# Causal masking of the exponentiated attention blocks moved from TensorE to GpSimd, and semaphores allocated and cleared per stage

A Trainium2 kernel in raw Bass, reviewed for correctness before it was run.

## The reference

~~~python
import numpy as np
import jax
import jax.numpy as jnp
def _softmax(x, axis=-1):
    return jax.nn.softmax(x, axis=axis)
def _gelu(x):
    return jax.nn.gelu(x, approximate=True)
def _silu(x):
    return jax.nn.silu(x)
def _sigmoid(x):
    return jax.nn.sigmoid(x)
def _layernorm(x, axis=-1, eps=1e-05):
    m = jnp.mean(x, axis=axis, keepdims=True)
    v = jnp.var(x, axis=axis, keepdims=True)
    return (x - m) / jnp.sqrt(v + eps)
def _scatter_add(tgt, idx, src, axis=0):
    return tgt.at[idx].add(src)
def _segment_sum(src, seg, n):
    return jax.ops.segment_sum(src, seg, n)
kernel_name = 'mk_sandwich_d2_jaxref_r8_f72051'
def setup_inputs(seed: int=0):
    np.random.seed(seed)
    _w = jnp.asarray
    def _L0_attn_setup():
        import jax, jax.numpy as jnp
        import numpy as np
        import math
        D_MODEL = 256
        NUM_HEADS = 16
        HEAD_DIM = D_MODEL // NUM_HEADS
        key = jax.random.key(seed)
        k_x, k_wqkv, k_bqkv, k_wo, k_bo = jax.random.split(key, 5)
        B, S = (2, 256)
        scale = 1.0 / math.sqrt(D_MODEL)
        return {'x': jax.random.normal(k_x, (B, S, D_MODEL), dtype=jnp.float32), 'w_qkv': jax.random.normal(k_wqkv, (3 * D_MODEL, D_MODEL), dtype=jnp.float32) * scale, 'b_qkv': jax.random.normal(k_bqkv, (3 * D_MODEL,), dtype=jnp.float32) * 0.01, 'w_out': jax.random.normal(k_wo, (D_MODEL, D_MODEL), dtype=jnp.float32) * scale, 'b_out': jax.random.normal(k_bo, (D_MODEL,), dtype=jnp.float32) * 0.01}
    _L0_attn_in = _L0_attn_setup()
    def _L0_ffn_setup():
        import jax, jax.numpy as jnp
        import numpy as np
        E, H, I, TOPK = (16, 256, 176, 4)
        B, S = (2, 128)
        key = jax.random.key(seed)
        ks = jax.random.split(key, 6)
        hidden_states = jax.random.normal(ks[0], (B, S, H), dtype=jnp.float32)
        topk_idx = jax.random.randint(ks[1], (B, S, TOPK), 0, E)
        topk_weight = jax.random.uniform(ks[2], (B, S, TOPK), dtype=jnp.float32) / TOPK
        gate_weight = jax.random.normal(ks[3], (E, I, H), dtype=jnp.float32) * (1.0 / np.sqrt(H))
        up_weight = jax.random.normal(ks[4], (E, I, H), dtype=jnp.float32) * (1.0 / np.sqrt(H))
        down_weight = jax.random.normal(ks[5], (E, H, I), dtype=jnp.float32) * (1.0 / np.sqrt(I))
        return {'hidden_states': hidden_states, 'topk_idx': topk_idx, 'topk_weight': topk_weight, 'gate_weight': gate_weight, 'up_weight': up_weight, 'down_weight': down_weight}
    _L0_ffn_in = _L0_ffn_setup()
    def _L1_attn_setup():
        import math
        import jax, jax.numpy as jnp
        import numpy as np
        def _alibi_slopes(n):
            def pow2_slopes(n):
                start = 2.0 ** (-2.0 ** (-(math.log2(n) - 3)))
                return [start * start ** i for i in range(n)]
            if math.log2(n).is_integer():
                return pow2_slopes(n)
            cp2 = 2 ** math.floor(math.log2(n))
            return pow2_slopes(cp2) + _alibi_slopes(2 * cp2)[0::2][:n - cp2]
        NUM_HEADS = 16
        key = jax.random.key(seed)
        ks = jax.random.split(key, 5)
        B, S, H = (2, 256, 256)
        return {'hidden_states': jax.random.normal(ks[0], (B, S, H), jnp.float32), 'w_qkv': jax.random.normal(ks[1], (H, 3 * H), jnp.float32) * H ** (-0.5), 'b_qkv': jax.random.normal(ks[2], (3 * H,), jnp.float32) * 0.02, 'w_proj': jax.random.normal(ks[3], (H, H), jnp.float32) * H ** (-0.5), 'b_proj': jax.random.normal(ks[4], (H,), jnp.float32) * 0.02}
    _L1_attn_in = _L1_attn_setup()
    def _L1_ffn_setup():
        import jax, jax.numpy as jnp
        import numpy as np
        def binarize_weight(w):
            alpha = jnp.mean(jnp.abs(w), axis=tuple(range(1, w.ndim)), keepdims=True)
            bw = jnp.where(w >= 0, 1.0, -1.0) * alpha
            return jax.lax.stop_gradient(bw - w) + w
        key = jax.random.key(seed)
        k1, k2, k3 = jax.random.split(key, 3)
        in_features, out_features = (256, 256)
        x = jax.random.normal(k1, (8, 256, in_features), dtype=jnp.float32)
        std = np.sqrt(2.0 / out_features).astype(np.float32)
        weight = jax.random.normal(k2, (out_features, in_features), dtype=jnp.float32) * std
        bias = jax.random.normal(k3, (out_features,), dtype=jnp.float32) * 0.01
        return {'x': x, 'weight': weight, 'bias': bias}
    _L1_ffn_in = _L1_ffn_setup()
    _d = {'L0_attn_x': _L0_attn_in['x'], 'L0_attn_w_qkv': _L0_attn_in['w_qkv'], 'L0_attn_b_qkv': _L0_attn_in['b_qkv'], 'L0_attn_w_out': _L0_attn_in['w_out'], 'L0_attn_b_out': _L0_attn_in['b_out'], 'L0_ffn_topk_idx': _L0_ffn_in['topk_idx'], 'L0_ffn_topk_weight': _L0_ffn_in['topk_weight'], 'L0_ffn_gate_weight': _L0_ffn_in['gate_weight'], 'L0_ffn_up_weight': _L0_ffn_in['up_weight'], 'L0_ffn_down_weight': _L0_ffn_in['down_weight'], 'L1_attn_w_qkv': _L1_attn_in['w_qkv'], 'L1_attn_b_qkv': _L1_attn_in['b_qkv'], 'L1_attn_w_proj': _L1_attn_in['w_proj'], 'L1_attn_b_proj': _L1_attn_in['b_proj'], 'L1_ffn_weight': _L1_ffn_in['weight'], 'L1_ffn_bias': _L1_ffn_in['bias']}
    _x0 = _d['L0_attn_x']
    _d['L0_attn_x'] = jax.random.normal(jax.random.fold_in(jax.random.key(seed), 1), (4, 1024, 256), dtype=_x0.dtype)
    del _x0
    return _d
def reference(L0_attn_x, L0_attn_w_qkv, L0_attn_b_qkv, L0_attn_w_out, L0_attn_b_out, L0_ffn_topk_idx, L0_ffn_topk_weight, L0_ffn_gate_weight, L0_ffn_up_weight, L0_ffn_down_weight, L1_attn_w_qkv, L1_attn_b_qkv, L1_attn_w_proj, L1_attn_b_proj, L1_ffn_weight, L1_ffn_bias):
    def _L0_attn_ref(x, w_qkv, b_qkv, w_out, b_out):
        import jax, jax.numpy as jnp
        import numpy as np
        import math
        D_MODEL = 256
        NUM_HEADS = 16
        HEAD_DIM = D_MODEL // NUM_HEADS
        B, S, D = x.shape
        H, Hd = (NUM_HEADS, HEAD_DIM)
        qkv = jnp.einsum('bsd,ed->bse', x, w_qkv) + b_qkv
        qkv = qkv.reshape(B, S, 3, H, Hd)
        q = jnp.transpose(qkv[:, :, 0], (0, 2, 1, 3))
        k = jnp.transpose(qkv[:, :, 1], (0, 2, 1, 3))
        v = jnp.transpose(qkv[:, :, 2], (0, 2, 1, 3))
        scores = jnp.einsum('bhqd,bhkd->bhqk', q, k) / math.sqrt(Hd)
        causal = jnp.triu(jnp.full((S, S), -jnp.inf, dtype=scores.dtype), k=1)
        scores = scores + causal[None, None]
        attn = jax.nn.softmax(scores, axis=-1)
        out = jnp.einsum('bhqk,bhkd->bhqd', attn, v)
        out = jnp.transpose(out, (0, 2, 1, 3)).reshape(B, S, D)
        return jnp.einsum('bsd,ed->bse', out, w_out) + b_out
    def _L0_ffn_ref(hidden_states, topk_idx, topk_weight, gate_weight, up_weight, down_weight):
        import jax, jax.numpy as jnp
        import numpy as np
        E, H, I, TOPK = (16, 256, 176, 4)
        B, S = (2, 128)
        b, s, h = hidden_states.shape
        n_tokens = b * s
        topk = topk_idx.shape[-1]
        x = hidden_states.reshape(n_tokens, h)
        flat_expert = topk_idx.reshape(-1)
        flat_weight = topk_weight.reshape(-1).astype(hidden_states.dtype)
        perm = jnp.argsort(flat_expert)
        tok = jnp.repeat(jnp.arange(n_tokens), topk)[perm]
        xs = x[tok]
        group_sizes = jnp.bincount(flat_expert, length=E).astype(jnp.int32)
        gate = jax.lax.ragged_dot(xs, jnp.swapaxes(gate_weight, 1, 2), group_sizes)
        up = jax.lax.ragged_dot(xs, jnp.swapaxes(up_weight, 1, 2), group_sizes)
        h_act = jax.nn.silu(gate) * up
        down = jax.lax.ragged_dot(h_act, jnp.swapaxes(down_weight, 1, 2), group_sizes)
        w_sorted = flat_weight[perm]
        out = jnp.zeros((n_tokens, h), hidden_states.dtype).at[tok].add(down * w_sorted[:, None])
        return out.reshape(b, s, h)
    def _L1_attn_ref(hidden_states, w_qkv, b_qkv, w_proj, b_proj):
        import math
        import jax, jax.numpy as jnp
        import numpy as np
        def _alibi_slopes(n):
            def pow2_slopes(n):
                start = 2.0 ** (-2.0 ** (-(math.log2(n) - 3)))
                return [start * start ** i for i in range(n)]
            if math.log2(n).is_integer():
                return pow2_slopes(n)
            cp2 = 2 ** math.floor(math.log2(n))
            return pow2_slopes(cp2) + _alibi_slopes(2 * cp2)[0::2][:n - cp2]
        NUM_HEADS = 16
        B, S, H = hidden_states.shape
        nh = NUM_HEADS
        hd = H // nh
        scale = 1.0 / hd
        qkv = hidden_states @ w_qkv + b_qkv
        q, k, v = jnp.split(qkv, 3, axis=-1)
        q = q.reshape(B, S, nh, hd)
        k = k.reshape(B, S, nh, hd)
        v = v.reshape(B, S, nh, hd)
        scores = jnp.einsum('bqhd,bkhd->bhqk', q, k) * scale
        slopes = jnp.asarray(_alibi_slopes(nh), dtype=scores.dtype)
        pos = jnp.arange(S)
        rel = (pos[None, :] - pos[:, None]).astype(scores.dtype)
        bias = slopes[:, None, None] * rel[None, :, :]
        causal = pos[None, :] <= pos[:, None]
        scores = jnp.where(causal[None, None], scores + bias[None], jnp.finfo(scores.dtype).min)
        attn = jax.nn.softmax(scores, axis=-1)
        out = jnp.einsum('bhqk,bkhd->bqhd', attn, v).reshape(B, S, H)
        return out @ w_proj + b_proj
    def _L1_ffn_ref(x, weight, bias):
        import jax, jax.numpy as jnp
        import numpy as np
        def binarize_weight(w):
            alpha = jnp.mean(jnp.abs(w), axis=tuple(range(1, w.ndim)), keepdims=True)
            bw = jnp.where(w >= 0, 1.0, -1.0) * alpha
            return jax.lax.stop_gradient(bw - w) + w
        bw = binarize_weight(weight)
        return jnp.einsum('bsi,oi->bso', x, bw) + bias
    x = L0_attn_x
    x = x + _layernorm(_L0_attn_ref(_layernorm(x, axis=-1), L0_attn_w_qkv, L0_attn_b_qkv, L0_attn_w_out, L0_attn_b_out), axis=-1)
    x = x + _layernorm(_L0_ffn_ref(_layernorm(x, axis=-1), L0_ffn_topk_idx, L0_ffn_topk_weight, L0_ffn_gate_weight, L0_ffn_up_weight, L0_ffn_down_weight), axis=-1)
    x = x + _layernorm(_L1_attn_ref(_layernorm(x, axis=-1), L1_attn_w_qkv, L1_attn_b_qkv, L1_attn_w_proj, L1_attn_b_proj), axis=-1)
    x = x + _layernorm(_L1_ffn_ref(_layernorm(x, axis=-1), L1_ffn_weight, L1_ffn_bias), axis=-1)
    return x
_drawn_inputs = setup_inputs
def setup_inputs(seed=0):
    import zlib
    import numpy as np
    out = dict(_drawn_inputs(seed))
    spreads = {}
    factors = {'L1_ffn_bias': 8.0}
    for name, (base, spread) in spreads.items():
        noise = np.random.default_rng([zlib.crc32(name.encode()), seed]).standard_normal(out[name].shape)
        drawn = base * np.exp(spread * noise) if base else spread * noise
        out[name] = jnp.asarray(drawn.astype(out[name].dtype))
    for name, factor in factors.items():
        out[name] = (out[name] * factor).astype(out[name].dtype)
    return out
~~~

## The kernel before

This version passed the check below.

Parts that the change does not touch are left out, as marked.

~~~python
from contextlib import ExitStack
import numpy as np
import concourse.bass as bass
from concourse import mybir
F32 = mybir.dt.float32
BF16 = mybir.dt.bfloat16
I32 = mybir.dt.int32
ALU = mybir.AluOpType
ACT = mybir.ActivationFunctionType
AX_X = mybir.AxisListType.X
P = 128
B, S, D = 4, 1024, 256
NH, HD = 16, 16
DC = D // P
NT = B * S // P
TB = S // P
NG = 4
GH = NH // NG
VW = P // GH
C = 512
NE, FI, TOPK = 16, 176, 4
FC = FI // 2
MT_TILES = 2
EPS = 1e-5
MASKED = -1e30
PARTS = 3
QK_ROWS = 6 * HD
POS_ROWS = 12
MAX_ROWS = PARTS
K_MAX = QK_ROWS + POS_ROWS
K_EXP = K_MAX + MAX_ROWS
Q_RUNS = [(0, 0, 3), (3, 0, 2), (5, 0, 1)]
K_RUNS = [(0, 0), (1, 0), (2, 0), (3, 1), (4, 1), (5, 2)]
LOADS = len(Q_RUNS) + len(K_RUNS) + 3
SLOTS = 4
LEAD = 11
GROUPS = B * NG
DEPTH = 3
PROBS = 4
FREE = 1
def maximum_units():
    units = []
    for cls in (0, 1):
        for n in range(1, 5):
            per = 4 // n if n < 3 else 1
            for h in range(0, GH, per):
                units.append((cls, list(range(h, h + per)), 4 * cls + n - 1, cls * C, n * P))
    for qb in range(4, 8):
        for h in range(GH):
            units.append((2, [h], qb, 0, C))
    return units
MAX_UNITS = maximum_units()
BLOCKS = [(kb, qc) for kb in range(TB) for qc in range(kb * P // C, S // C)]
ORDER = ("EEEMMEEMEMEEMEMEVEEEMMEEMEMEMEMEEMVEEEMMEMVEEEMMEMVEEEMMEMV"
         "EEEMMEMVEEEMMEMMVEEEMMEMVEEEMVEMMMVMMVMMV")
def attention_steps():
    ahead = []
    for g in range(GROUPS + 2):
        units = [("M", g, i) for i in range(len(MAX_UNITS))]
        ahead += units[:3] + [("T", g - 1)] + units[3:] + [("F", g)]
    per_group = len(MAX_UNITS) + 2
    assert ORDER.count("M") == per_group
    def real(steps):
        return [s for s in steps if 0 <= s[1] < GROUPS]
    at = per_group + LEAD
    before, groups = real(ahead[:at]), []
    for g in range(GROUPS):
        own = {"E": iter([("E", g, n, h) for n in range(len(BLOCKS)) for h in range(GH)]),
               "V": iter([("V", g, n) for n in range(len(BLOCKS))]),
               "M": iter(ahead[at:at + per_group])}
        at += per_group
        steps = []
        for kind in ORDER:
            steps.append(next(own[kind]))
            if kind == "V" and BLOCKS[steps[-1][2]] in ((3, 0), (7, 1)):
                steps.append(("O", g, BLOCKS[steps[-1][2]][1]))
        assert all(next(i, None) is None for i in own.values())
        groups.append(real(steps))
    return before, groups
def relative(groups, it):
    return [(s[0], s[1] - NG * it, *s[2:]) for group in groups[NG * it:NG * (it + 1)] for s in group]
BEFORE, STEPS = attention_steps()
BODY = relative(STEPS, 0)
LAST = relative(STEPS, B - 1)
assert BODY == relative(STEPS, 1) == relative(STEPS, B - 2)
def banks(steps):
    return sum(s[0] in "MT" for s in steps)
def sandwich(nc, io, out):
    with ExitStack() as ctx:
        def sb(name, shape, dt=F32):
            return ctx.enter_context(nc.sbuf_tensor(name, shape, dt))
        def sem(name):
            return ctx.enter_context(nc.semaphore(name))
        q_dram = nc.dram_tensor("q_parts", [B, NG, PARTS, HD, GH, S], BF16).ap()
        k_dram = nc.dram_tensor("k_parts", [B, NG, PARTS, HD, GH, S], BF16).ap()
        v_dram = nc.dram_tensor("values", [B, NG, P, TB, P], F32).ap()
        o_dram = nc.dram_tensor("heads", [B, NG, P, S], F32).ap()
        i_dram = nc.dram_tensor("inverses", [B * NH, S], F32).ap()
        x = sb("x", [P, NT, D])
        w_qkv = sb("w_qkv", [P, 2, DC, 3 * D])
        b_qk = sb("b_qk", [P, 2, 4])
        b_v = sb("b_v", [P, 2, D])
        w_out = sb("w_out", [P, 2, DC, D])
        b_out = sb("b_out", [P, 2, D])
        ident = sb("ident", [P, P])
        ident_b = sb("ident_b", [P, P], BF16)
        mask_exp = sb("mask_exp", [P, P], BF16)
        mask_max = sb("mask_max", [P, P], BF16)
        eps = sb("eps", [P, 1])
        stats = sb("stats", [P, 2, 4, 6])
        moments = sb("moments", [P, 2, 4, 2])
        rstd = sb("rstd", [P, 2, 4])
        shift = sb("shift", [P, 2, 4])
        norm = sb("norm", [P, 2, 4, D])
        normT = sb("normT", [P, 2, DC * C])
        psum = ctx.enter_context(nc.psum_tensor("psum", [P, 8, C], F32))
        big = psum[:, 0:4, :].rearrange("p (u h) c -> p u (h c)", u=2)
        ring, accs = psum[:, 4:6, :], psum[:, 6:8, :]
        loaded = sem("loaded")
        scaled = sem("scaled")
        with nc.Block() as block:
            loads = [(x[:], io["x"].rearrange("(t p) d -> p t d", p=P)),
                     (w_qkv[:], io["w_qkv"]), (b_qk[:], io["b_qk"]), (b_v[:], io["b_v"]),
                     (w_out[:], io["w_out"]), (b_out[:], io["b_out"]),
                     (ident[:], io["ident"]), (ident_b[:], io["ident_b"]), (mask_exp[:], io["mask_exp"]),
                     (mask_max[:], io["mask_max"])]
            @block.sync
            def _(sp):
                for dst, src in loads:
                    sp.dma_start(dst, src).then_inc(loaded, 16)
                sp.wait_ge(loaded, 16 * len(loads))
            @block.vector
            def _(dve):
                nc.vector.memset(eps[:], EPS).then_inc(scaled, 1)
                dve.wait_ge(loaded, 16 * len(loads))
                for layer in range(2):
                    nc.vector.tensor_scalar(b_qk[:, layer, 0:2], b_qk[:, layer, 0:2], (0.25, 0.0625)[layer], None,
                                            ALU.mult).then_inc(scaled, 1)
        for layer in range(2):
            project_qkv(nc, sem, layer, dict(
                x=x, w_qkv=w_qkv, b_qk=b_qk, b_v=b_v, ident=ident, eps=eps, stats=stats, moments=moments, rstd=rstd,
                norm=norm, normT=normT, big=big, ring=ring, accs=accs,
                q_dram=q_dram, k_dram=k_dram, v_dram=v_dram))
            attend(nc, sem, layer, dict(
                ident_b=ident_b, mask_exp=mask_exp, mask_max=mask_max, psum=psum,
                q_dram=q_dram, k_dram=k_dram, v_dram=v_dram, o_dram=o_dram, pos_q=io["pos_q"], pos_k=io["pos_k"]))
            project_out(nc, sem, layer, dict(
                x=x, w_out=w_out, b_out=b_out, eps=eps, stats=stats, moments=moments, rstd=rstd, shift=shift, norm=norm, big=big, o_dram=o_dram, i_dram=i_dram))
            if layer == 0:
                experts(nc, sem, io, dict(
                    x=x, ident=ident, eps=eps, stats=stats, moments=moments, rstd=rstd, shift=shift, norm=norm, normT=normT,
                    big=big, ring=ring, accs=accs))
        linear(nc, sem, io, out, dict(
            x=x, ident=ident, eps=eps, stats=stats, moments=moments, rstd=rstd, shift=shift, norm=norm, normT=normT,
            big=big, ring=ring))
def project_qkv(nc, sem, layer, t):
    x, norm, normT = t["x"], t["norm"], t["normT"]
    stats, moments, rstd = t["stats"], t["moments"], t["rstd"]
    big, ring, accs = t["big"], t["ring"], t["accs"]
    scale = (0.25, 0.0625)[layer]
    n = f"p{layer}_"
    stats_done = sem(n + "stats_done")
    stats_seen = sem(n + "stats_seen")
    moments_done = sem(n + "moments_done")
    std_done = sem(n + "std_done")
    rstd_done = sem(n + "rstd_done")
    norm_done = sem(n + "norm_done")
    transposed = sem(n + "transposed")
# ... lines 169 to 177 left out
    ones_set = sem(n + "ones_set")
    stores = 4 * 2 + NG
    with (nc.sbuf_tensor(n + "qk32", [P, 4, C], F32) as qk32,
          nc.sbuf_tensor(n + "parts", [P, 2, 4, PARTS, C], BF16) as parts,
          nc.sbuf_tensor(n + "values", [P, 2, 4, NG, P], F32) as values,
          nc.Block() as block):
        @block.gpsimd
        def _(pool):
            nc.gpsimd.memset(values[:], 1.0).then_inc(ones_set, 1)
        @block.sync
        def _(sp):
# ... lines 189 to 254 left out
        def _(act):
            act.sem_inc(normT_done, FREE)
            act.sem_inc(qk_left, FREE)
            with act.Fori(0, B) as b:
# ... lines 259 to 266 left out
                for u in range(2):
                    k = 2 * b + u
                    act.wait_ge(stored[u], FREE + 16 * stores * b)
                    for m in range(4):
                        act.wait_ge(qk_made, 4 * k + m + 1)
                        act.wait_ge(low_done, FREE + 4 * k)
                        for dst in (qk32[:, m, :], parts[:, u, m, 0, :]):
                            nc.scalar.activation(dst, ring[:, m % 2, :], ACT.Identity,
                                                 bias=t["b_qk"][:, layer, m:m + 1],
                                                 scale=scale if m < 2 else 1.0).then_inc(qk_left, 1)
        @block.tensor
        def _(pe):
            pe.sem_inc(transposed, FREE)
            pe.sem_inc(v_made, FREE)
            with pe.Fori(0, B) as b:
                for u in range(2):
# ... lines 283 to 285 left out
                    for s in range(4):
                        for c in range(DC):
                            last = nc.tensor.transpose(big[:, u, c * C + s * P:c * C + (s + 1) * P],
                                                       norm[:, u, s, c * P:(c + 1) * P], t["ident"][:])
                    last.then_inc(transposed, 1)
                for u in range(2):
                    k = 2 * b + u
                    pe.wait_ge(normT_done, FREE + k + 1)
                    for m in range(4):
# ... lines 295 to 298 left out
                        for c in range(DC):
                            last = nc.tensor.matmul(ring[:, m % 2, :],
                                                    t["w_qkv"][:, layer, c, m * P:(m + 1) * P],
                                                    normT[:, u, c * C:(c + 1) * C], start=c == 0, stop=c == DC - 1)
                        last.then_inc(qk_made, 1)
                    for s in range(4):
                        if s % 2 == 0:
# ... lines 306 to 311 left out
                        if s % 2:
                            last.then_inc(v_made, 1)
def attend(nc, sem, layer, t):
    scores, ring, accs = t["psum"][:, 0:DEPTH, :], t["psum"][:, DEPTH:2 * DEPTH, :], t["psum"][:, 6:8, :]
    n = f"a{layer}_"
    with ExitStack() as ctx:
        def sb(name, shape, dt=F32):
            return ctx.enter_context(nc.sbuf_tensor(n + name, shape, dt))
        qT = sb("qT", [P, SLOTS, GH, S], BF16)
        kT = sb("kT", [P, SLOTS, GH, S], BF16)
        val = sb("val", [P, SLOTS, TB, P])
        prob = sb("prob", [P, PROBS, GH, C])
        tops = sb("tops", [P, SLOTS, 3, 4, GH])
        rest = sb("rest", [P, SLOTS, 2 * 4 * GH])
        topp = sb("topp", [P, SLOTS, PARTS, GH, 8], BF16)
        topT = sb("topT", [PARTS * GH * 8, SLOTS, P], BF16)
        heads = sb("heads", [P, 2, C])
        arrived = [sem(n + f"arrived{i}") for i in range(SLOTS)]
# ... lines 330 to 332 left out
        scores_made = sem(n + "scores_made")
        scores_free = sem(n + "scores_free")
        prob_used = sem(n + "prob_used")
        heads_left = sem(n + "heads_left")
        top_merged = sem(n + "top_merged")
        top_high = sem(n + "top_high")
        top_rest = sem(n + "top_rest")
        top_mid = sem(n + "top_mid")
        top_low = sem(n + "top_low")
        stored = [sem(n + f"stored{i}") for i in range(2)]
        def loop(eng, run):
            run(BEFORE, 0, 0)
            with eng.Fori(0, B - 1) as it:
                run(BODY, it, banks(BEFORE))
            run(LAST, B - 1, banks(BEFORE))
        n_blocks = len(BLOCKS)
        def where(g):
            return g % SLOTS, g // SLOTS
        with nc.Block() as block:
            @block.sync
            def _(sp):
                def load(it, g):
                    s, more = where(g)
                    b = bass.ds(it + more, 1)
                    for block0, part, count in Q_RUNS:
                        sp.dma_start(qT[block0 * HD:(block0 + count) * HD, s],
                                     t["q_dram"][b, s, part:part + count].rearrange("b a r j t -> (b a r) j t"))\
                            .then_inc(arrived[s], 16)
                    for block0, part in K_RUNS:
                        sp.dma_start(kT[block0 * HD:(block0 + 1) * HD, s],
                                     t["k_dram"][b, s, part].rearrange("b r j t -> (b r) j t"))\
                            .then_inc(arrived[s], 16)
                    sp.dma_start(qT[QK_ROWS:K_MAX, s], t["pos_q"][layer, s]).then_inc(arrived[s], 16)
                    sp.dma_start(kT[QK_ROWS:K_EXP, s], t["pos_k"][layer, s]).then_inc(arrived[s], 16)
                    sp.dma_start(val[:, s], t["v_dram"][b, s].rearrange("b p k c -> (b p) k c"))\
                        .then_inc(arrived[s], 16)
                def run(steps, it, first):
                    r = 0
                    for step in steps:
                        g = step[1]
                        s, more = where(g)
                        if step[0] in "MT":
                            made = first + r + it * banks(BODY)
                            r += 1
                        if step[0] == "T":
                            sp.wait_ge(ring_free, DEPTH + made + 1)
                            for part in range(PARTS):
                                rows = slice(part * GH * 8, (part + 1) * GH * 8)
                                sp.dma_start(qT[K_MAX + part:K_MAX + part + 1, s],
                                             topT[rows, s, :]).then_inc(toprows[s], 16)
                        if step[0] == "O":
                            qc = step[2]
                            sp.wait_ge(heads_left, 2 + 2 * (NG * it + g) + qc + 1)
                            dst = t["o_dram"][bass.ds(it, 1), g, :, qc * C:(qc + 1) * C]
                            sp.dma_start(dst.rearrange("b r t -> (b r) t"), heads[:, qc, :])\
                                .then_inc(stored[qc], 16)
                            if qc and steps is not LAST:
                                sp.wait_ge(prob_used, PROBS + n_blocks * (NG * it + g + 1))
                                load(it, g + SLOTS)
                for i in range(SLOTS):
# ... lines 393 to 398 left out
                for qc in range(2):
                    sp.wait_ge(stored[qc], FREE + 16 * GROUPS)
            @block.tensor
            def _(pe):
                pe.sem_inc(prob_used, PROBS)
                def run(steps, it, first):
                    r = 0
                    for step in steps:
                        g = step[1]
                        s, more = where(g)
                        G = NG * it + g
# ... lines 410 to 413 left out
                        if step[0] == "M":
                            cls, hs, qb, k0, keys = MAX_UNITS[step[2]]
                            if step[2] == 0:
                                pe.wait_ge(arrived[s], 16 * LOADS * (it + more + 1))
                            pe.wait_ge(ring_free, made + 1)
                            for i, h in enumerate(hs):
                                cols = ring[:, bank, i * keys:(i + 1) * keys]
                                last = nc.tensor.matmul(cols, qT[0:K_MAX, s, h, qb * P:(qb + 1) * P],
                                                        kT[0:K_MAX, s, h, k0:k0 + keys],
                                                        start=i == 0, stop=cls == 2, skip_group_check=True)
                                if cls < 2:
                                    last = nc.tensor.matmul(cols[:, keys - P:keys], t["ident_b"][:], t["mask_max"][:],
                                                            start=False, stop=True, skip_group_check=True)
                            last.then_inc(ring_made, 1)
                        if step[0] == "T":
                            pe.wait_ge(top_low, G + 1)
                            pe.wait_ge(ring_free, made + 1)
                            nc.tensor.transpose(ring[:, bank, 0:P // 2].bitcast(BF16)[0:PARTS * GH * 8, :],
                                                topp[:, s].rearrange("p a h q -> p (a h q)"), t["ident_b"][:])\
                                .then_inc(ring_made, 1)
                        if step[0] == "E":
                            _, _, n, h = step
                            kb, qc = BLOCKS[n]
                            e = GH * (n_blocks * G + n) + h
                            slot = (GH * (n_blocks * g + n) + h) % DEPTH
                            if n == 0 and h == 0:
                                pe.wait_ge(toprows[s], FREE + 16 * PARTS * (it + more + 1))
                            pe.wait_ge(scores_free, e + 1)
                            q0, q1 = max(kb * P, qc * C), (qc + 1) * C
                            diagonal = kb * P >= qc * C
                            last = nc.tensor.matmul(scores[:, slot, 0:q1 - q0],
                                                    kT[0:K_EXP, s, h, kb * P:(kb + 1) * P],
                                                    qT[0:K_EXP, s, h, q0:q1],
                                                    start=True, stop=not diagonal, skip_group_check=True)
                            if diagonal:
                                last = nc.tensor.matmul(scores[:, slot, 0:P], t["ident_b"][:], t["mask_exp"][:],
                                                        start=False, stop=True, skip_group_check=True)
                            last.then_inc(scores_made, 1)
                        if step[0] == "V":
                            n = step[2]
                            kb, qc = BLOCKS[n]
                            v = n_blocks * G + n
                            pe.wait_ge(scores_free, DEPTH + GH * (v + 1))
                            if kb == 0:
                                pe.wait_ge(heads_left, 2 * G + qc + 1)
                            q0, q1 = max(kb * P, qc * C), (qc + 1) * C
                            for h in range(GH):
                                last = nc.tensor.matmul(accs[h * VW:(h + 1) * VW, qc, q0 - qc * C:C],
                                                        val[:, s, kb, h * VW:(h + 1) * VW],
                                                        prob[:, n % PROBS, h, 0:q1 - q0],
                                                        start=kb == 0, stop=kb == 4 * qc + 3,
                                                        skip_group_check=True)
                            last.then_inc(prob_used, 1)
                loop(pe, run)
            @block.scalar
            def _(act):
                act.sem_inc(scores_free, DEPTH)
                act.sem_inc(heads_left, 2)
                def run(steps, it, _):
                    for step in steps:
                        G = NG * it + step[1]
                        if step[0] == "E":
                            _, _, n, h = step
                            kb, qc = BLOCKS[n]
                            e = GH * (n_blocks * G + n) + h
                            slot = (GH * (n_blocks * step[1] + n) + h) % DEPTH
                            width = (qc + 1) * C - max(kb * P, qc * C)
                            act.wait_ge(scores_made, e + 1)
                            if h == 0:
                                act.wait_ge(prob_used, n_blocks * G + n + 1)
                            nc.scalar.activation(prob[:, n % PROBS, h, 0:width], scores[:, slot, 0:width], ACT.Exp)\
                                .then_inc(scores_free, 1)
                        if step[0] == "O":
                            qc = step[2]
                            act.wait_ge(prob_used, PROBS + n_blocks * G + BLOCKS.index((4 * qc + 3, qc)) + 1)
                            act.wait_ge(stored[qc], FREE + 16 * G)
                            nc.scalar.copy(heads[:, qc, :], accs[:, qc, :]).then_inc(heads_left, 1)
                loop(act, run)
            @block.vector
            def _(dve):
                dve.sem_inc(ring_free, DEPTH)
                def run(steps, it, first):
                    r = 0
                    for step in steps:
                        g = step[1]
                        s, more = where(g)
                        G = NG * it + g
# ... lines 501 to 511 left out
                        if step[0] == "F":
                            dve.wait_ge(ring_free, DEPTH + first + r + it * banks(BODY))
                            nc.vector.tensor_tensor(tops[:, s, 1], tops[:, s, 1], tops[:, s, 2], ALU.max)\
                                .then_inc(top_merged, 1)
                            top = tops[:, s, 0:2].rearrange("p c q h -> p (c q) h")
                            left = rest[:, s].rearrange("p (q h) -> p q h", h=GH)
                            def part(i):
                                return topp[:, s, i].rearrange("p h q -> p q h")
                            dve.wait_ge(top_merged, G + 1)
                            nc.vector.tensor_scalar(part(0), top, -1.0, None, ALU.mult).then_inc(top_high, 1)
                            dve.wait_ge(top_high, G + 1)
                            nc.vector.scalar_tensor_tensor(left, top, -1.0, part(0), ALU.mult, ALU.subtract)\
                                .then_inc(top_rest, 1)
                            dve.wait_ge(top_rest, G + 1)
                            nc.vector.tensor_copy(part(1), left).then_inc(top_mid, 1)
                            dve.wait_ge(top_mid, G + 1)
                            nc.vector.tensor_tensor(part(2), left, part(1), ALU.subtract).then_inc(top_low, 1)
                        if step[0] == "T":
                            dve.wait_ge(toprows[s], FREE + 16 * PARTS * (it + more))
                            nc.vector.tensor_copy(topT[:, s, :],
                                                  ring[:, bank, 0:P // 2].bitcast(BF16)[0:PARTS * GH * 8, :])\
                                .then_inc(ring_free, 1)
                loop(dve, run)
def project_out(nc, sem, layer, t):
    x, y = t["x"], t["norm"]
    stats, moments, rstd, shift, big = t["stats"], t["moments"], t["rstd"], t["shift"], t["big"]
    n = f"o{layer}_"
    arrived = [sem(n + f"arrived{u}") for u in range(2)]
    den_loaded = sem(n + "den_loaded")
    den_inverted = sem(n + "den_inverted")
    inv_stored = sem(n + "inv_stored")
    scaled = sem(n + "scaled")
    y_made = sem(n + "y_made")
    y_left = sem(n + "y_left")
    stats_done = sem(n + "stats_done")
    stats_seen = sem(n + "stats_seen")
    moments_done = sem(n + "moments_done")
    std_done = sem(n + "std_done")
    rstd_done = sem(n + "rstd_done")
# ... lines 551 to 553 left out
    with (nc.sbuf_tensor(n + "heads_in", [P, 2, DC, C], F32) as heads_in,
          nc.sbuf_tensor(n + "inverse", [P, 2, DC, C], F32) as inverse,
          nc.sbuf_tensor(n + "denominators", [P, C], F32) as den, nc.Block() as block):
        rows = t["o_dram"].rearrange("b g (j r) t -> (b g j) r t", r=VW)
        halves = t["i_dram"].rearrange("h (u t) -> (h u) t", u=2)
        @block.sync
        def _(sp):
            sp.dma_start(den[:], rows[:, HD, :].rearrange("h (u t) -> h u t", u=2)).then_inc(den_loaded, 16)
# ... lines 562 to 573 left out
        @block.gpsimd
        def _(pool):
            with pool.Fori(0, B) as b:
                for u in range(2):
                    pool.wait_ge(arrived[u], 16 * 2 * DC * (b + 1))
                    nc.gpsimd.tensor_tensor(heads_in[:, u], heads_in[:, u], inverse[:, u], ALU.mult)\
                        .then_inc(scaled, 1)
        @block.tensor
        def _(pe):
            pe.sem_inc(y_made, FREE)
            with pe.Fori(0, B) as b:
                for u in range(2):
                    pe.wait_ge(scaled, 2 * b + u + 1)
                    pe.wait_ge(y_left, FREE + 4 * b)
                    for s in range(4):
# ... lines 589 to 592 left out
                        if s % 2:
                            last.then_inc(y_made, 1)
        @block.vector
        def _(dve):
# ... lines 597 to 645 left out
def experts(nc, sem, io, t):
# ... lines 647 to 649 left out
    with ExitStack() as ctx:
        def sb(name, shape, dt=F32):
            return ctx.enter_context(nc.sbuf_tensor("e_" + name, shape, dt))
# ... lines 653 to 681 left out
        with nc.Block() as block:
            @block.sync
            def _(sp):
                sp.dma_start(idx[:], io["topk_idx"].rearrange("(n p) k -> p n k", p=P)).then_inc(routing, 16)
                sp.dma_start(chosen_w[:], io["topk_weight"].rearrange("(n p) k -> p n k", p=P)).then_inc(routing, 16)
                sp.dma_start(expert_no[:], io["expert_no"]).then_inc(routing, 16)
                with sp.Fori(0, NE // 2) as i:
                    for e in range(2):
# ... lines 690 to 696 left out
            def _(dve):
# ... lines 698 to 700 left out
                def link(ins):
                    steps[0] += 1
                    ins.then_inc(chain, 1)
                    dve.wait_ge(chain, steps[0])
                for s in range(nt):
                    link(nc.vector.bn_stats(stats[:, 0, s, :], x[:, s, :]))
# ... lines 707 to 768 left out
            def _(pe):
# ... lines 770 to 772 left out
                for s in range(nt):
                    for c in range(DC):
                        last = nc.tensor.transpose(big[:, 0, (c * nt + s) * P:(c * nt + s + 1) * P],
                                                   norm[:, 0, s, c * P:(c + 1) * P], t["ident"][:])
                last.then_inc(transposed, 1)
                pe.wait_ge(normT_done, 1)
                pe.wait_ge(share_done, 1)
                nc.tensor.matmul(accs[:, 0, :], zero[:], normT[:, 0, 0:C], start=True, stop=True,
                                 skip_group_check=True)
                with pe.Fori(0, NE // 2) as i:
                    for e in range(2):
                        pe.wait_ge(w_arrived[e], 32 * (i + 1))
                        pe.wait_ge(act_done, FREE + nt * 2 * i)
                        for s in range(nt):
                            for c in range(DC):
                                last = nc.tensor.matmul(big[:, e, s * C:s * C + 2 * FI],
                                                        normT[:, 0, (c * nt + s) * P:(c * nt + s + 1) * P],
                                                        w_in[:, e, c, :], start=c == 0, stop=c == DC - 1)
                            last.then_inc(in_made, 1)
                    for e in range(2):
                        pe.wait_ge(act_done, FREE + nt * (2 * i + e) + nt)
                        pe.wait_ge(actT_done, FREE + 2 * i)
                        for c in range(2):
                            for s in range(nt):
                                last = nc.tensor.transpose(ring[0:FC, e, (c * nt + s) * P:(c * nt + s + 1) * P],
                                                           act_in[:, e, s, c * FC:(c + 1) * FC], t["ident"][:])
                        last.then_inc(act_transposed, 1)
                    for e in range(2):
                        pe.wait_ge(actT_done, FREE + 2 * i + e + 1)
                        for s in range(nt):
                            for c in range(2):
                                last = nc.tensor.matmul(accs[:, 0, s * D:(s + 1) * D],
                                                        act_inT[:, e, c, s * P:(s + 1) * P], w_down[:, e, c, :],
                                                        start=False, stop=True, skip_group_check=True)
                        last.then_inc(down_done, 1)
def linear(nc, sem, io, out, t):
    x, norm, normT, big, ring = t["x"], t["norm"], t["normT"], t["big"], t["ring"]
    stats, moments, rstd, shift = t["stats"], t["moments"], t["rstd"], t["shift"]
    with ExitStack() as ctx:
        def sb(name, shape, dt=F32):
            return ctx.enter_context(nc.sbuf_tensor("l_" + name, shape, dt))
# ... lines 814 to 848 left out
        with nc.Block() as block:
            @block.sync
            def _(sp):
                sp.dma_start(w[:], io["w_ffn"].rearrange("(c p) i -> p c i", p=P)).then_inc(loaded, 16)
                sp.dma_start(bias[:, 0, :], io["b_ffn"]).then_inc(loaded, 16)
                with sp.Fori(0, B) as b:
                    for u in range(2):
# ... lines 856 to 887 left out
            def _(dve):
# ... lines 889 to 892 left out
                def link(ins):
                    steps[0] += 1
                    ins.then_inc(chain, 1)
                    dve.wait_ge(chain, steps[0])
                dve.wait_ge(sizes, DC)
                link(nc.vector.tensor_scalar(alpha[:], alpha[:], 1.0 / D, None, ALU.mult))
# ... lines 899 to 959 left out
            def _(pe):
# ... lines 961 to 963 left out
                for co in range(DC):
                    for ci in range(DC):
                        last = nc.tensor.transpose(ring[:, 0, ci * D + co * P:ci * D + (co + 1) * P],
                                                   binary[:, co, ci * P:(ci + 1) * P], t["ident"][:])
                last.then_inc(binary_transposed, 1)
                pe.wait_ge(binaryT_done, 1)
                with pe.Fori(0, B) as b:
                    for u in range(2):
# ... lines 972 to 974 left out
                        for s in range(4):
                            for c in range(DC):
                                last = nc.tensor.transpose(big[:, u, c * C + s * P:c * C + (s + 1) * P],
                                                           norm[:, u, s, c * P:(c + 1) * P], t["ident"][:])
                        last.then_inc(transposed, 1)
                    for u in range(2):
                        k = 2 * b + u
                        pe.wait_ge(normT_done, k + 1)
                        for s in range(4):
# ... lines 984 to 987 left out
                            if s % 2:
                                last.then_inc(y_made, 1)
def three_parts(a):
    bf16 = mybir.dt.np(BF16)
    high = a.astype(bf16)
    rest = a - high.astype(np.float32)
    mid = rest.astype(bf16)
    low = (rest - mid.astype(np.float32)).astype(bf16)
    return [p.astype(np.float32) for p in (high, mid, low)]
def constants():
    bf16 = mybir.dt.np(BF16)
    i = np.arange(P)
    pos = np.arange(S)
    near, far = (pos % P).astype(np.float32), (pos // P * P).astype(np.float32)
    start = 2.0 ** (-2.0 ** (-(np.log2(NH) - 3)))
    slopes = np.array([start * start ** n for n in range(NH)]).astype(np.float32).reshape(NG, GH)
    pos_q = np.zeros((2, NG, POS_ROWS, GH, S), np.float32)
    pos_k = np.zeros((2, NG, POS_ROWS + MAX_ROWS, GH, S), np.float32)
    pos_k[:, :, POS_ROWS:] = 1.0
    for n, part in enumerate(three_parts(slopes)):
        for m, place in enumerate((far, near)):
            row = 4 * n + 2 * m
            pos_q[1, :, row] = part[:, :, None]
            pos_k[1, :, row] = place
            pos_q[1, :, row + 1] = -place
            pos_k[1, :, row + 1] = part[:, :, None]
    return {
        "ident": np.eye(P, dtype=np.float32),
        "ident_b": np.eye(P, dtype=bf16),
        "mask_exp": np.where(i[:, None] > i[None, :], MASKED, 0.0).astype(bf16),
        "mask_max": np.where(i[None, :] > i[:, None], MASKED, 0.0).astype(bf16),
        "pos_q": pos_q.astype(bf16),
        "pos_k": pos_k.astype(bf16),
        "expert_no": np.broadcast_to(np.arange(NE, dtype=np.float32), (P, NE)),
    }
def layouts(a):
    order = np.arange(2 * D).reshape(4, 2, GH, HD).transpose(0, 1, 3, 2).reshape(-1)
    order = np.concatenate([order, np.arange(2 * D, 3 * D)])
    w_qkv = np.stack([a["L0_attn_w_qkv"].T, a["L1_attn_w_qkv"]])[:, :, order]
    b_qkv = np.stack([a["L0_attn_b_qkv"], a["L1_attn_b_qkv"]])
    w_out = np.stack([a["L0_attn_w_out"].T, a["L1_attn_w_proj"]])
    rows = (P, 2, D)
    w_in = np.concatenate([a["L0_ffn_gate_weight"], a["L0_ffn_up_weight"]], axis=1)
    return {
        "x": a["L0_attn_x"].reshape(B * S, D),
        "w_qkv": w_qkv.reshape(2, DC, P, 3 * D).transpose(2, 0, 1, 3),
        "b_qk": b_qkv[:, order[:2 * D]].reshape(2, 4, P).transpose(2, 0, 1),
        "b_v": np.broadcast_to(b_qkv[:, 2 * D:], rows),
        "w_out": w_out.reshape(2, DC, P, D).transpose(2, 0, 1, 3),
        "b_out": np.broadcast_to(np.stack([a["L0_attn_b_out"], a["L1_attn_b_proj"]]), rows),
        "w_in": w_in.transpose(0, 2, 1).reshape(NE, DC, P, 2 * FI).transpose(0, 2, 1, 3),
        "w_down": a["L0_ffn_down_weight"].transpose(0, 2, 1).reshape(NE, 2, FC, D).transpose(0, 2, 1, 3),
        "topk_idx": a["L0_ffn_topk_idx"].reshape(MT_TILES * P, TOPK),
        "topk_weight": a["L0_ffn_topk_weight"].reshape(MT_TILES * P, TOPK),
        "w_ffn": a["L1_ffn_weight"],
        "b_ffn": np.broadcast_to(a["L1_ffn_bias"], (P, D)),
    }
def kernel(**inputs):
# ... lines 1046 to 1050 left out
    io = {name: nc.dram_tensor(f"in_{name}", v.shape, mybir.dt.from_np(v.dtype), kind="ExternalInput").ap()
          for name, v in arrays.items()}
    out = nc.dram_tensor("out_x", (B, S, D), F32, kind="ExternalOutput").ap()
# ... lines 1054 to 1057 left out
~~~

## The change

The diagonal score blocks used to get a second matmul that added -1e30 to the forbidden entries before the exponential. That matmul and its mask constant are removed. GpSimd now zeroes the forbidden entries of `prob` with an `affine_select` after the exponential, and the value matmul of a diagonal block waits for it through `causal`. Semaphores are now allocated per stage, then cleared and freed at each stage boundary, so later stages can use the same ones again.

~~~diff
--- before.py
+++ after.py
@@ -50,8 +50,9 @@
             units.append((2, [h], qb, 0, C))
     return units
 MAX_UNITS = maximum_units()
 BLOCKS = [(kb, qc) for kb in range(TB) for qc in range(kb * P // C, S // C)]
+DIAGONAL = [BLOCKS.index((kb, kb * P // C)) for kb in range(TB)]
 ORDER = ("EEEMMEEMEMEEMEMEVEEEMMEEMEMEMEMEEMVEEEMMEMVEEEMMEMVEEEMMEMV"
          "EEEMMEMVEEEMMEMMVEEEMMEMVEEEMVEMMMVMMVMMV")
 def attention_steps():
     ahead = []
@@ -88,10 +89,16 @@
 def sandwich(nc, io, out):
     with ExitStack() as ctx:
         def sb(name, shape, dt=F32):
             return ctx.enter_context(nc.sbuf_tensor(name, shape, dt))
+        in_use = []
         def sem(name):
-            return ctx.enter_context(nc.semaphore(name))
+            in_use.append(nc.alloc_semaphore(name))
+            return in_use[-1]
+        def stage_ends():
+            nc.clear_and_free_semaphores(in_use)
+            nc.all_engine_barrier()
+            in_use.clear()
         q_dram = nc.dram_tensor("q_parts", [B, NG, PARTS, HD, GH, S], BF16).ap()
         k_dram = nc.dram_tensor("k_parts", [B, NG, PARTS, HD, GH, S], BF16).ap()
         v_dram = nc.dram_tensor("values", [B, NG, P, TB, P], F32).ap()
         o_dram = nc.dram_tensor("heads", [B, NG, P, S], F32).ap()
@@ -103,9 +110,8 @@
         w_out = sb("w_out", [P, 2, DC, D])
         b_out = sb("b_out", [P, 2, D])
         ident = sb("ident", [P, P])
         ident_b = sb("ident_b", [P, P], BF16)
-        mask_exp = sb("mask_exp", [P, P], BF16)
         mask_max = sb("mask_max", [P, P], BF16)
         eps = sb("eps", [P, 1])
         stats = sb("stats", [P, 2, 4, 6])
         moments = sb("moments", [P, 2, 4, 2])
@@ -121,9 +127,9 @@
         with nc.Block() as block:
             loads = [(x[:], io["x"].rearrange("(t p) d -> p t d", p=P)),
                      (w_qkv[:], io["w_qkv"]), (b_qk[:], io["b_qk"]), (b_v[:], io["b_v"]),
                      (w_out[:], io["w_out"]), (b_out[:], io["b_out"]),
-                     (ident[:], io["ident"]), (ident_b[:], io["ident_b"]), (mask_exp[:], io["mask_exp"]),
+                     (ident[:], io["ident"]), (ident_b[:], io["ident_b"]),
                      (mask_max[:], io["mask_max"])]
             @block.sync
             def _(sp):
                 for dst, src in loads:
@@ -135,22 +141,27 @@
                 dve.wait_ge(loaded, 16 * len(loads))
                 for layer in range(2):
                     nc.vector.tensor_scalar(b_qk[:, layer, 0:2], b_qk[:, layer, 0:2], (0.25, 0.0625)[layer], None,
                                             ALU.mult).then_inc(scaled, 1)
+        stage_ends()
         for layer in range(2):
             project_qkv(nc, sem, layer, dict(
                 x=x, w_qkv=w_qkv, b_qk=b_qk, b_v=b_v, ident=ident, eps=eps, stats=stats, moments=moments, rstd=rstd,
                 norm=norm, normT=normT, big=big, ring=ring, accs=accs,
                 q_dram=q_dram, k_dram=k_dram, v_dram=v_dram))
+            stage_ends()
             attend(nc, sem, layer, dict(
-                ident_b=ident_b, mask_exp=mask_exp, mask_max=mask_max, psum=psum,
+                ident_b=ident_b, mask_max=mask_max, psum=psum,
                 q_dram=q_dram, k_dram=k_dram, v_dram=v_dram, o_dram=o_dram, pos_q=io["pos_q"], pos_k=io["pos_k"]))
+            stage_ends()
             project_out(nc, sem, layer, dict(
                 x=x, w_out=w_out, b_out=b_out, eps=eps, stats=stats, moments=moments, rstd=rstd, shift=shift, norm=norm, big=big, o_dram=o_dram, i_dram=i_dram))
+            stage_ends()
             if layer == 0:
                 experts(nc, sem, io, dict(
                     x=x, ident=ident, eps=eps, stats=stats, moments=moments, rstd=rstd, shift=shift, norm=norm, normT=normT,
                     big=big, ring=ring, accs=accs))
+                stage_ends()
         linear(nc, sem, io, out, dict(
             x=x, ident=ident, eps=eps, stats=stats, moments=moments, rstd=rstd, shift=shift, norm=norm, normT=normT,
             big=big, ring=ring))
 def project_qkv(nc, sem, layer, t):
@@ -345,8 +356,10 @@
             with eng.Fori(0, B - 1) as it:
                 run(BODY, it, banks(BEFORE))
             run(LAST, B - 1, banks(BEFORE))
         n_blocks = len(BLOCKS)
+        causal = sem(n + "causal")
+        exps_seen = sem(n + "exps_seen")
         def where(g):
             return g % SLOTS, g // SLOTS
         with nc.Block() as block:
             @block.sync
@@ -439,22 +452,21 @@
                             if n == 0 and h == 0:
                                 pe.wait_ge(toprows[s], FREE + 16 * PARTS * (it + more + 1))
                             pe.wait_ge(scores_free, e + 1)
                             q0, q1 = max(kb * P, qc * C), (qc + 1) * C
-                            diagonal = kb * P >= qc * C
                             last = nc.tensor.matmul(scores[:, slot, 0:q1 - q0],
                                                     kT[0:K_EXP, s, h, kb * P:(kb + 1) * P],
                                                     qT[0:K_EXP, s, h, q0:q1],
-                                                    start=True, stop=not diagonal, skip_group_check=True)
-                            if diagonal:
-                                last = nc.tensor.matmul(scores[:, slot, 0:P], t["ident_b"][:], t["mask_exp"][:],
-                                                        start=False, stop=True, skip_group_check=True)
+                                                    start=True, stop=True)
                             last.then_inc(scores_made, 1)
                         if step[0] == "V":
                             n = step[2]
                             kb, qc = BLOCKS[n]
                             v = n_blocks * G + n
-                            pe.wait_ge(scores_free, DEPTH + GH * (v + 1))
+                            if n in DIAGONAL:
+                                pe.wait_ge(causal, TB * G + DIAGONAL.index(n) + 1)
+                            else:
+                                pe.wait_ge(scores_free, DEPTH + GH * (v + 1))
                             if kb == 0:
                                 pe.wait_ge(heads_left, 2 * G + qc + 1)
                             q0, q1 = max(kb * P, qc * C), (qc + 1) * C
                             for h in range(GH):
@@ -531,8 +543,21 @@
                             nc.vector.tensor_copy(topT[:, s, :],
                                                   ring[:, bank, 0:P // 2].bitcast(BF16)[0:PARTS * GH * 8, :])\
                                 .then_inc(ring_free, 1)
                 loop(dve, run)
+            @block.gpsimd
+            def _(pool):
+                def run(steps, it, _):
+                    for step in steps:
+                        if step[0] == "E" and step[2] in DIAGONAL and step[3] == GH - 1:
+                            G, n = NG * it + step[1], step[2]
+                            pool.wait_ge(scores_free, DEPTH + GH * (n_blocks * G + n + 1))
+                            pool.sem_inc(exps_seen, 1)
+                            own = prob[:, n % PROBS, :, 0:P]
+                            nc.gpsimd.affine_select(out=own, in_=own, compare_op=ALU.is_ge, fill=0.0, base=0,
+                                                    pattern=[[0, GH], [1, P]], channel_multiplier=-1)\
+                                .then_inc(causal, 1)
+                loop(pool, run)
 def project_out(nc, sem, layer, t):
     x, y = t["x"], t["norm"]
     stats, moments, rstd, shift, big = t["stats"], t["moments"], t["rstd"], t["shift"], t["big"]
     n = f"o{layer}_"
@@ -1013,9 +1038,8 @@
             pos_k[1, :, row + 1] = part[:, :, None]
     return {
         "ident": np.eye(P, dtype=np.float32),
         "ident_b": np.eye(P, dtype=bf16),
-        "mask_exp": np.where(i[:, None] > i[None, :], MASKED, 0.0).astype(bf16),
         "mask_max": np.where(i[None, :] > i[:, None], MASKED, 0.0).astype(bf16),
         "pos_q": pos_q.astype(bf16),
         "pos_k": pos_k.astype(bf16),
         "expert_no": np.broadcast_to(np.arange(NE, dtype=np.float32), (P, NE)),
~~~

## The check

The check is the build for the chip, then a run in the instruction-level simulator with its race detector on. The run must end, and the outputs must be finite and agree with the reference within bounds. The ways it can end:

A. it passes
B. a data race: two accesses to the same memory (SBUF, PSUM or DRAM) that nothing orders, a PSUM bank conflict among them
C. a semaphore race: a wait that different increments can meet, or an increment or clear that is not ordered with a wait and can change what the wait sees
D. deadlock or hang: instructions wait on each other for ever, whether the build finds the cycle, the simulator stops, or the run times out
E. NaN or inf turns up in an output or on the way
F. wrong values: finite, but they differ from the reference by more than the check allows
G. a read of memory that was never written or still holds another tile's data, or an access out of bounds
H. the build refuses the kernel: no space, an operand or instruction that the hardware rules do not allow, or a check of the builder such as low-precision accumulation
I. the chip stops the program with an error

## The review, before the run

**Range of the unmasked exponential (least trusted).** Previously the forbidden entries reached `ACT.Exp` at about -1e30 and became 0. Now `nc.scalar.activation(prob[...], scores[...], ACT.Exp)` sees their real scores. The subtracted maximum comes from the `M` units, which still apply `mask_max`. It therefore covers only allowed keys and does not bound the forbidden ones.

In layer 0 there is no position term. Scores have a spread of about 1, so the forbidden exponents stay near ten or below.

In layer 1, `pos_q` and `pos_k` add slope·(k − q), which is positive for future keys.
- The first slope is `2.0 ** (-2.0 ** (-(np.log2(NH) - 3)))` = 2^-0.5 = 0.7071.
- Inside a diagonal block k − q reaches 127, so the bias reaches 89.80. At 126 it is 89.10.
- fp32 exp overflows above 88.72.
- The content score is q·k/16 over 16 roughly unit-variance products, a spread of about 0.25.
- For q = 0 the maximum is just s(0,0), so the exponent at k = 127 is about 89.8 ± 0.35.

Head 0 of layer 1 should therefore write +inf into `prob` in almost every diagonal block, over four batches and eight blocks each. `affine_select` replaces those entries with 0.0, so the value matmul need not see them. The infinity still exists as an instruction's output. A simulator that demands finite results from each instruction stops there. One that examines only final outputs lets it pass.

**`prob` ordering.**
- ACT writes a block, and Pool waits `scores_free >= DEPTH + GH * (n_blocks * G + n + 1)`. That covers the initial 3 plus all four exponentials of every block through this one.
- Pool rewrites columns 0:P for all heads and raises `causal`.
- PE waits `causal >= TB * G + DIAGONAL.index(n) + 1`. Columns past P are covered through Pool's own wait.
- Reuse is safe. ACT needs `prob_used >= n_blocks * G + n + 1`, meaning the V step four blocks back has finished, and that step had waited for Pool if its block was diagonal. Twelve blocks modulo four slots is 0, so slot numbers agree across groups.

**Counts.** `BLOCKS` has 12 entries. `DIAGONAL` is 0, 2, 4, 6, 8, 9, 10, 11, which is eight and equals `TB`. Pool raises `causal` eight times per group and 128 times in all. The last PE wait is 8·15 + 8 = 128. `exps_seen` is raised and never waited for, which does no harm.

**Deadlock.** Pool depends only on `scores_free`. Every E step of a block precedes its V step in `ORDER`, and ACT needs only older V steps. No cycle was found.

**Select geometry.** Scores have keys on partitions and queries along the free dimension. The diagonal block occupies the first 128 columns, because q0 = kb·P there. The expression j − p ≥ 0 keeps q ≥ k. Pattern `[[0, GH], [1, P]]` matches `[P, GH, P]`. Pool touches only SBUF.

**PSUM.** Each E matmul is now one closed group with `start=True, stop=True` in banks 0–2. `ring` has banks 3–5 and `accs` has 6–7. Dropping `skip_group_check` there looks sound.

**Semaphore reuse.** The clear comes after the Block has ended and before `nc.all_engine_barrier()`. Stage buffers were already reused across Block ends in the passing version, so a Block end must already order the engines. DMA counts are consumed inside `attend`: `arrived` and `toprows` by PE, `stored` by the final SP wait. The last stage's semaphores are not cleared, which does not matter for one run. A residual risk is that the race detector takes a dimmer view of the clear.

**Build.** The `mask_exp` load, argument and constant are all removed in the visible code. No space grows.

Chances: A 0.31, B 0.03, C 0.05, D 0.03, E 0.50, F 0.02, G 0.01, H 0.04, I 0.01.

Forecast: E.

## The result

The version produced NaN or inf.

~~~text
NonfiniteError: dt.float32@psum_set:[[4096, 128], [1, 512]]_acted has 4 nonfinite elements, 0.006103515625%
~~~

## The repair

A later version passed the same check. Against the failing version:

~~~diff
--- before.py
+++ after.py
@@ -17,18 +17,19 @@
 NG = 4
 GH = NH // NG
 VW = P // GH
 C = 512
 NE, FI, TOPK = 16, 176, 4
 FC = FI // 2
 MT_TILES = 2
 EPS = 1e-5
 MASKED = -1e30
+OFFSET = 16.0
 PARTS = 3
 QK_ROWS = 6 * HD
 POS_ROWS = 12
 MAX_ROWS = PARTS
 K_MAX = QK_ROWS + POS_ROWS
 K_EXP = K_MAX + MAX_ROWS
 Q_RUNS = [(0, 0, 3), (3, 0, 2), (5, 0, 1)]
 K_RUNS = [(0, 0), (1, 0), (2, 0), (3, 1), (4, 1), (5, 2)]
 LOADS = len(Q_RUNS) + len(K_RUNS) + 3
@@ -524,26 +525,28 @@
                         if step[0] == "F":
                             dve.wait_ge(ring_free, DEPTH + first + r + it * banks(BODY))
                             nc.vector.tensor_tensor(tops[:, s, 1], tops[:, s, 1], tops[:, s, 2], ALU.max)\
                                 .then_inc(top_merged, 1)
                             top = tops[:, s, 0:2].rearrange("p c q h -> p (c q) h")
                             left = rest[:, s].rearrange("p (q h) -> p q h", h=GH)
                             def part(i):
                                 return topp[:, s, i].rearrange("p h q -> p q h")
                             dve.wait_ge(top_merged, G + 1)
-                            nc.vector.tensor_scalar(part(0), top, -1.0, None, ALU.mult).then_inc(top_high, 1)
+                            nc.vector.tensor_scalar(part(0), top, OFFSET, -1.0, ALU.add, ALU.mult)\
+                                .then_inc(top_high, 1)
                             dve.wait_ge(top_high, G + 1)
-                            nc.vector.scalar_tensor_tensor(left, top, -1.0, part(0), ALU.mult, ALU.subtract)\
+                            nc.vector.scalar_tensor_tensor(left, top, OFFSET, part(0), ALU.add, ALU.add)\
                                 .then_inc(top_rest, 1)
                             dve.wait_ge(top_rest, G + 1)
-                            nc.vector.tensor_copy(part(1), left).then_inc(top_mid, 1)
+                            nc.vector.tensor_scalar(part(1), left, -1.0, None, ALU.mult).then_inc(top_mid, 1)
                             dve.wait_ge(top_mid, G + 1)
-                            nc.vector.tensor_tensor(part(2), left, part(1), ALU.subtract).then_inc(top_low, 1)
+                            nc.vector.scalar_tensor_tensor(part(2), left, -1.0, part(1), ALU.mult, ALU.subtract)\
+                                .then_inc(top_low, 1)
                         if step[0] == "T":
                             dve.wait_ge(toprows[s], FREE + 16 * PARTS * (it + more))
                             nc.vector.tensor_copy(topT[:, s, :],
                                                   ring[:, bank, 0:P // 2].bitcast(BF16)[0:PARTS * GH * 8, :])\
                                 .then_inc(ring_free, 1)
                 loop(dve, run)
             @block.gpsimd
             def _(pool):
                 def run(steps, it, _):
~~~

## Which parts matter

Each of these was run through the same check:

- only the part of the repair at lines 26 to 26 (from `PARTS = 3`) of the failing version: produced NaN or inf, as before

## Why

**The lines.** The change removed the matmul that added `mask_exp` to the diagonal score blocks. What remains before the exponential is one matmul with `start=True, stop=True`. `nc.scalar.activation(prob[...], scores[...], ACT.Exp)` therefore runs on the true scores of forbidden keys. The `affine_select` with `fill=0.0` comes only afterwards.

**Why the subtracted maximum does not protect those scores.** The `M` units still apply `mask_max`, so `tops` holds each query's maximum over allowed keys only. Step `F` negates it and splits it into three bf16 parts. Those parts reach the score matmul through `qT` rows from `K_MAX` on. Allowed exponents stay near or below 0, but nothing bounds the forbidden ones.

**Arithmetic, layer 1.**
- The first slope is 2^-0.5 = 0.7071, and the position term is slope·(k − q).
- Inside a diagonal block k − q reaches 127. The term is 89.80 at distance 127, 89.10 at 126 and 88.39 at 125.
- fp32 exp overflows above about 88.72, and `prob` is F32.
- The content score has a spread of about 0.25. It can push an entry at distance 125 over the limit, or hold one at 126 under it.
- The next slope, 0.5, gives only 63.5. Layer 0 has no position term and its scores spread about 1. Head 0 of layer 1 is thus the only source that fits.

**The message.** The shape `[[4096, 128], [1, 512]]` is one 512-column slot of PSUM read by the activation; 4 of 65536 elements is 0.006103515625%. A diagonal block has one entry at distance 127, two at 126 and three at 125, so four overflows fit. Diagonal blocks of width 512 are (0, 0) and (4, 1). The message names no layer, head or block, so layer 1, head 0 rests on the arithmetic alone.

**The repair.** `OFFSET = 16.0` is added to the maximum before it is subtracted. The worst exponent falls to about 74 and the exponential to about 1e32, which is finite. `affine_select` then zeroes it. For allowed keys every probability is scaled by e^-16, about 1.1e-7. The row sum used as denominator is scaled alike, so the division in `project_out` cancels it.

The four step-`F` lines belong together:
- `part(0)` becomes the bf16 of −(top + 16).
- `left` becomes top + 16 + `part(0)`, which has the opposite sign from before.
- `part(1)` and `part(2)` therefore negate `left`.
- The three parts sum to −(top + 16).

By arithmetic, changing only `part(0)` would put the 16 back through the old `left` (not run). The constant by itself was run and failed as before, because nothing used it. No line of the repair is unrelated.

The repair removes the infinity where it arises and does not merely hide it. It is a fixed margin, however, not a bound. About 104.7 is now available against 89.8, so a content difference of roughly 15 would overflow again.

**Not settled.** Whether the final output of the failing version would have been right is not known, since the run stopped first. The repaired version keeps the GpSimd select and the semaphore clears shown above, and it passed, so neither needed changing.

## On a chip

Probably little harm: by the code, every overflowed entry belongs to a key after its query (partition greater than column in the block), where `affine_select` writes `fill=0.0` before the value matmul reads it. The Trainium skill page "ScalarE: Activation LUTs" says that exp overflows for far positive inputs. Nothing shown states how `affine_select` treats an infinite input on silicon, so harmlessness rests on the code alone.

## The review in hindsight

The review named the cause and chose the right letter. The deciding step was to ask what the subtracted maximum covers: "It therefore covers only allowed keys and does not bound the forbidden ones." It then worked out the largest position term with numbers, 0.7071·127 = 89.80 against 88.72, instead of assuming that a softmax exponent cannot be positive.

It placed the overflow in head 0 of layer 1, which fits the four elements reported. It also saw that the select would overwrite the infinities. It left open whether the check looks at each instruction's result, although ending E reads "in an output or on the way", and it put 0.31 on a pass. The run settled the point for the activation: the error is raised on the activation's own result.

Its statement that nearly every diagonal block overflows is not shown by the run, which stopped at one activation. The argument does not depend on it. Its concern about the race detector and the semaphore clear is closed by the repaired version, which passed with the clears shown in the change still in place.

## What to carry to other kernels

When a mask moves from before an exponential to after it, compute the largest exponent of the entries that are no longer masked. A maximum taken over allowed entries does not bound them, least of all with a position bias that grows towards the forbidden side. Zeroing the entries afterwards does not satisfy a check that inspects the activation's own result. A constant added to the subtracted maximum cancels in a division by the sum of the same exponentials and buys headroom, but check that the overflow limit plus the constant exceeds the worst bias plus the content spread, and that the constant is not so large that the allowed exponentials underflow.
